# A change to a kernel

A Trainium2 kernel in raw Bass. Each change is traced through the code before it is run; then its result is given, and at the end why.

## The inputs

From the reference program:

~~~python
kernel_name = 'mk_gnn_preln_d2_gnn_r8_32d1f5'
~~~

The reference program's inputs, by name, type and shape:

~~~text
x: float32 [12500, 128]
src: int32 [200000]
dst: int32 [200000]
edge_type_4: int32 [200000]
edge_weight: float32 [200000]
L0_gnn_W1: float32 [4, 128, 128]
L0_gnn_root1: float32 [128, 128]
L0_gnn_b1: float32 [128]
L0_gnn_W2: float32 [4, 128, 128]
L0_gnn_root2: float32 [128, 128]
L0_gnn_b2: float32 [128]
L1_gnn_W: float32 [128, 128]
L1_gnn_b: float32 [128]
~~~

## The kernel

This version passes the check below. Parts that the changes do not touch are left out, as marked.

~~~python
import concourse.bass as bass
from concourse import mybir
from contextlib import ExitStack
P = 128
CG = 4
UG = 4
UC = CG * UG
RING = 4
NSLOT = RING * UC
W = 48
XR = 4
BT = 7
# ... lines 13 to 17 left out
def build(nc, x, src, dst, etype, weight, W1, root1, b1, W2, root2, b2, W3, b3, out):
# ... lines 19 to 24 left out
    RD = R * D
    NT = -(-N // P)
    last_rows = N - (NT - 1) * P
    ACC = max(NT * P, N + W)
    C = -(-E // P)
    tail_edges = E - (C - 1) * P
    NG = -(-C // CG)
    NU = -(-NG // UG)
    NI = -(-NU // RING)
    last_units = NU - (NI - 1) * RING
    last_chunks = C - (NU - 1) * UC
# ... lines 36 to 39 left out
    RAW = RING * UG
    WIN = max(2 * UC * RW, 4 * CT * P)
# ... lines 42 to 44 left out
    assert NT % BT == 0 and RING == XR
    assert D == P and RD == 512 and NU == NT and NT % 2 == 0 and last_units == 2 and NI > 4
    assert NG <= 512 and MB >= 4 and CT > 1 and NSLOT <= P and NG > (NU - 1) * UG + 2
# ... lines 48 to 52 left out
    with ctx:
        def sb(name, shape, dt=fp32):
            return ctx.enter_context(nc.sbuf_tensor(name, shape, dt))
        def sem(name):
            return ctx.enter_context(nc.semaphore(name))
# ... lines 58 to 62 left out
        base_f = sb("base_f", [P, NG])
        base_i = sb("base_i", [1, NG], i32)
        first_node = sb("first_node", [P, NU * UG])
        idx = sb("idx", [P, NSLOT], i32)
        rows = sb("rows", [P, NSLOT, D])
        win = sb("win", [P, WIN])
        wide = win[:, 0:2 * UC * RW].rearrange("p (a c w) -> p a c w", a=2, w=RW)
        window = win[:, 0:NSLOT * W].rearrange("p (s w) -> p s w", w=W)
        gwindow = win[:, 0:RD]
        lists = [win[:, a * CT * P:(a + 1) * CT * P] for a in range(4)]
        sums = sb("sums", [P, 2, UG, RW])
        x_rows = sb("x_rows", [P, XR, D])
        h_rows = sb("h_rows", [P, XR, D])
        hT = sb("hT", [P, 2, P])
        tile_T = sb("tile_T", [P, 2, P])
        st = sb("st", [P, 2, RD])
        gagg = st[:, 0, :]
        first_f = st[:, 1, 0:P]
# ... lines 81 to 99 left out
        bank = [ctx.enter_context(nc.psum_tensor(f"bank{k}", [P, 512], fp32)) for k in range(8)]
        list_ps, first_ps, base_ps, w3_ps, ext_ps, extg_ps = bank[4:8], bank[3], bank[0], bank[5], bank[6], bank[7]
        half_ps, mix_ps, wide_ps, own0_ps, turn_ps = bank[0:4], bank[4], bank[5], bank[6], bank[7]
        own_ps = turn_ps[:, P:2 * P]
        agg_ps, fin_ps, end_ps = bank[0:4], bank[4:6], bank[7]
        HC = UC // 2
        iota_ps = bank[6][:, 0:W]
        match_ps = bank[6][:, 64:64 + HC * W].rearrange("p (c w) -> p c w", w=W)
        s_first, s_first_f, s_first_t = sem("s_first"), sem("s_first_f"), sem("s_first_t")
        s_list = [sem(f"s_list{k}") for k in range(4)]
        s_weights = sem("s_weights")
        s_const, s_const_d = sem("s_const"), sem("s_const_d")
        s_cast_a, s_cast_d = sem("s_cast_a"), sem("s_cast_d")
        s_turned = sem("s_turned")
        s_copied_d, s_copied_a = sem("s_copied_d"), sem("s_copied_a")
        s_base, s_base_c = sem("s_base"), sem("s_base_c")
        s_ext, s_ext_t, s_ext_b, s_extg = sem("s_ext"), sem("s_ext_t"), sem("s_ext_b"), sem("s_extg")
        s_flag = sem("s_flag")
        s_w3, s_w3c = sem("s_w3"), sem("s_w3c")
        s_clear = sem("s_clear")
# ... lines 120 to 126 stand in the diff
            sem(n) for n in ("s_stats", "s_mv", "s_std", "s_rstd", "s_shift", "s_norm", "s_tab"))
        s_wide, s_half, s_sums, s_mix = (sem(n) for n in ("s_wide", "s_half", "s_sums", "s_mix"))
        s_hturn, s_hT, s_own0, s_own0_add = (sem(n) for n in ("s_hturn", "s_hT", "s_own0", "s_own0_add"))
        s_prep, s_fin, s_fin_a, s_fin_d = (sem(n) for n in ("s_prep", "s_fin", "s_fin_a", "s_fin_d"))
        s_own, s_own_sb, s_zero = sem("s_own"), sem("s_own_sb"), sem("s_zero")
        s_load = [sem(f"s_load{k}") for k in range(2)]
        s_hload = [sem(f"s_hload{k}") for k in range(2)]
        s_x, s_tabled = [sem(f"s_x{b}") for b in range(NB)], [sem("s_tabled_a"), sem("s_tabled_b")]
        s_stored = [sem("s_stored0"), sem("s_stored1")]
        s_gidx, s_grow = sem("s_gidx"), sem("s_grow")
        s_gs, s_gwindow, s_gagg, s_gagg_sb, s_gmix, s_gacc = (
            sem(n) for n in ("s_gs", "s_gwindow", "s_gagg", "s_gagg_sb", "s_gmix", "s_gacc"))
        def wait(eng, s, v):
            if isinstance(v, int) and v <= 0:
                return
            eng.wait_ge(s, v)
        def hold(eng, at=None):
            if not isinstance(at, int):
                eng.sem_inc(s_hold)
        def first(b, n):
            return isinstance(b, int) and b < n
        def units(unit, first_unit=0):
            for u in range(first_unit, NU):
                unit(u // RING, u % RING)
        def fours(eng, tile):
            for v in range(XR):
                tile(v, v, 0)
            with eng.Fori(1, NT // XR) as i:
                for v in range(XR):
                    tile(i * XR + v, v, i)
            for v in range(NT % XR):
                tile(NT // XR * XR + v, v, NT // XR)
        def groups_of(u):
            return range(UG) if not isinstance(u, int) else range(min(UG, NG - u * UG))
        def chunks_of(u):
            return UC if not isinstance(u, int) else min(UC, C - u * UC)
        def group_chunks(u, q):
# ... lines 164 to 173 stand in the diff
            return len(range(s, NT // 2, 2))
        def stored_by(r, s, n):
            return 16 * ((0, NT // 2, NT // 2 + pairs_of(s))[r] + n)
        def loaded_by(t, n):
            return 16 * (n + 1 + (isinstance(t, int) and t >= NT - 2))
        def x_loads(s):
            return 16 * (pairs_of(s) + ((NT // 2 - 1) % 2 == s))
        def fin_of(t, s):
            return end_ps if isinstance(t, int) and t == NT - 1 else fin_ps[s]
        def wide_of(t):
            return half_ps[t - (NT - 2)] if isinstance(t, int) and t >= NT - 2 else wide_ps
        def block(b):
            return acc[:, b * BT * P:(b + 1) * BT * P].rearrange("p (t d) -> p t d", d=D)
        def block_parts(b):
            if b < NB - 1:
                return [(0, BT, P)]
            return [(0, BT - 1, P), (BT - 1, BT, last_rows)]
        ZB = EARLY
        TURNS = (1, 2, 0, 3)
        TABLED = [16 * sum(len(block_parts(b)) for b in bs) for bs in (range(ZB), range(ZB, NB))]
# ... lines 194 to 197 left out
        def _(eng):
# ... lines 199 to 223 left out
            def load_pair(to, fr, t, signal):
                s = t % XR
# ... lines 226 to 232 left out
            for t in range(0, XR, 2):
                load_pair(x_rows, x, t, s_load)
# ... lines 235 to 250 left out
            for t in range(0, XR, 2):
                load_pair(h_rows, table0, t, s_hload)
            for t in range(NT):
                eng.wait_ge(s_fin_a, t + 1)
                eng.dma_start(table1[t * P:(t + 1) * P, :], st[:, t % 2, :]).then_inc(s_stored[t % 2], 16)
                if t % 2 == 1 and t - 1 + XR < NT:
                    eng.wait_ge(s_own, t + 1)
                    load_pair(x_rows, x, t - 1 + XR, s_load)
                    load_pair(h_rows, table0, t - 1 + XR, s_hload)
            for t in range(0, NT, 2):
                s = t // 2 % 2
                eng.wait_ge(s_fin_a, t + (NT + 2))
                eng.wait_ge(s_fin_d, t + 2)
                eng.dma_start(table2[t * P:(t + 2) * P, :].rearrange("(a p) d -> p a d", p=P),
                              st[:, s, :].rearrange("p (a d) -> p a d", a=2)).then_inc(s_stored[s], 16)
            def load_x2(t):
                s = t % XR
                eng.dma_start(x_rows[:, s:s + 2, :], table2[t * P:(t + 2) * P, D:2 * D].rearrange("(a p) d -> p a d", p=P)
                              ).then_inc(s_load[s // 2], 16)
            for s in range(2):
                eng.wait_ge(s_stored[s], stored_by(2, s, 0))
            eng.wait_ge(s_own, NT)
            for t in range(0, XR, 2):
                load_x2(t)
            for t in range(0, NT, 2):
                s = t // 2 % 2
                if t < NT - 2:
                    eng.wait_ge(s_fin_d, t + (NT + 2))
                    eng.dma_start(out[t * P:(t + 2) * P, :].rearrange("(a p) d -> p a d", p=P),
                                  st[:, s, 0:2 * D].rearrange("p (a d) -> p a d", a=2)).then_inc(s_stored[s], 16)
                else:
                    for k in range(2):
                        n = tile_rows(t + k)
                        eng.wait_ge(s_fin_d, t + k + (NT + 1))
                        eng.dma_start(out[(t + k) * P:(t + k) * P + n, :], st[0:n, s, k * D:(k + 1) * D]).then_inc(s_stored[s], 16)
                if t + XR < NT:
                    load_x2(t + XR)
            for s in range(2):
                eng.wait_ge(s_stored[s], stored_by(2, s, x_loads(s) // 16))
        @program.gpsimd
        def _(eng):
            eng.memset(ident[:, :], 0.0).then_inc(s_const, 1)
            eng.wait_ge(s_const, 1)
            eng.affine_select(out=ident[:, :], in_=ident[:, :], compare_op=ALU.not_equal, fill=1.0,
                              base=0, pattern=[[-1, P]], channel_multiplier=1).then_inc(s_const, 1)
            eng.iota(iota[:, :], [[1, RD]], base=0, channel_multiplier=0,
                     allow_small_or_imprecise_dtypes=True).then_inc(s_const, 1)
            eng.iota(first_node[:, :], [[P, NU], [0, UG]], base=0, channel_multiplier=0,
                     allow_small_or_imprecise_dtypes=True).then_inc(s_const, 1)
            def gather(table, slot, signal):
                eng.indirect_dma_start(
                    out=rows[:, slot, :], out_offset=None, in_=table[:, :],
                    in_offset=bass.IndirectOffsetOnAxis(ap=idx[:, slot:slot + 1], axis=0)).then_inc(signal, 16)
            def gather_unit(table, r, i, v):
                u = i * RING + v
                eng.wait_ge(s_idx, u + (r * NU + 1))
# ... lines 307 to 313 stand in the diff
            narrow = eng.value_load(flag[0:1, 0:1], min_val=0, max_val=1)
            def table_ready(r):
                if r == 0:
                    for k in range(2):
                        eng.wait_ge(s_tabled[k], TABLED[k])
                else:
                    for s in ((1, 0) if r == 1 else (0, 1)):
                        eng.wait_ge(s_stored[s], stored_by(r, s, 0))
            def fast(r):
                table_ready(r)
                units(lambda i, v: gather_unit(gathered[r], r, i, v), first_unit=0 if r else RING)
            def general(r):
                table_ready(r)
                with eng.Fori(0, C) as c:
                    eng.wait_ge(s_gidx, c + (r * C + 1))
                    hold(eng)
                    gather(gathered[r], 0, s_grow)
            with eng.If(narrow == 1):
# ... lines 332 to 339 stand in the diff
        @program.scalar
        def _(eng):
            def root_of_var(e, p, n):
                eng.wait_ge(s_mv, e + 1)
                eng.activation(std[:, p, 0:n], mv[:, p, 0:n, 1], ACT.Sqrt, bias=eps[:, 0:1]).then_inc(s_std, 1)
            def normalise(out_rows, in_rows, p, k):
                n = out_rows.shape[0]
                return eng.activation(out_rows, in_rows, ACT.Relu, bias=shift[0:n, p, k:k + 1], scale=rstd[0:n, p, k:k + 1])
            def table_rows(b, last):
                if b < last:
                    root_of_var(b + 1, (b + 1) % 2, BT)
                eng.wait_ge(s_shift, b + 1)
                for lo, hi, n in block_parts(b):
                    for t in range(lo, hi):
                        a = block(b)[0:n, t, :]
                        ins = normalise(a, a, b % 2, t)
                ins.then_inc(s_tab, 1)
            eng.wait_ge(s_const_d, N_CONST_D)
            root_of_var(0, 0, BT)
# ... lines 359 to 361 left out
            eng.activation(lists[0][:, 0:full], lists[0][:, 0:full].bitcast(i32), ACT.Copy)
            part = lists[0][0:C - full, full:full + P]
            eng.activation(part, part.bitcast(i32), ACT.Copy).then_inc(s_cast_a, 1)
            table_rows(EARLY - 1, EARLY - 1)
            def copy_lists(a):
                for t in range(MB):
                    n = TURNS.index(a) * MB + t
                    w = min(512, C - t * 512)
                    eng.wait_ge(s_turned, n + 1)
                    eng.activation((type_col if a == 0 else w_col)[:, t * 512:t * 512 + w], list_ps[n % 4][:, 0:w],
                                   ACT.Copy).then_inc(s_copied_a, 1)
            copy_lists(0)
            copy_lists(3)
            root_of_var(EARLY, EARLY % 2, BT)
            for b in range(EARLY, NB):
                table_rows(b, NB - 1)
            def clear_early():
                eng.wait_ge(s_tabled[0], TABLED[0])
                eng.memzero(acc[:, 0:ZB * BT * P]).then_inc(s_zero, 1)
            eng.wait_ge(s_weights, 16 * N_WEIGHTS)
            eng.wait_ge(s_flag, 1)
# ... lines 383 to 426 stand in the diff
                    u = i * RING + v
                    for q in range(UG):
                        n = group_chunks(u, q) if first(u, RING) else 0
                        g, p = u * UG + q, q % 2
                        if n:
                            root_of_var(NB + g, p, n)
                        if q == 0 and not first(u, 3):
                            finish0(u - 3, (v - 3) % 2, i * 2 + (v - 3) // 2)
                        if q < 2 and not first(u, 1):
                            sums_out(u - 1, v - 1, q, 2)
                        if q == 2:
                            own_turned(u, v % 2)
                        if n:
                            eng.wait_ge(s_shift, NB + g + 1)
                            for k in range(n):
                                slot = rows[:, v * UC + q * CG + k, :]
                                ins = normalise(slot, slot, p, k)
                            ins.then_inc(s_norm, 1)
                        if q == 2 and u == 1:
# ... lines 446 to 452 stand in the diff
                sums_out(NU - 1, NU - 1, 1, NG - (NU - 1) * UG - 2)
                wide_out(NT - 3, (NT - 3) % 2, (NT - 3) // 2)
                eng.wait_ge(s_acc, NG)
                eng.wait_ge(s_own0_add, NT)
                prep(0, NT - 2, (NT - 2) % 2)
                eng.wait_ge(s_own, NT - 2)
                prep(0, NT - 1, (NT - 1) % 2)
                own_out(NT - 3)
                for t in range(NT - 2, NT):
                    wide_out(t, t % 2, t // 2)
                for t in range(NT - 2, NT):
                    own_out(t)
            def fast(r):
                def unit(i, v):
                    u = i * RING + v
                    if r == 1 and not first(u, 2):
                        finish1(u - 2, (u - 2) % XR, (u - 2) // XR, NB + RAW)
                    if not first(u, 1):
                        eng.wait_ge(s_acc, u * UG + (r * NG + UG) if not isinstance(u, int) else r * NG + min(u * UG + UG, NG))
# ... lines 472 to 476 left out
            def general(r):
                if r == 0:
                    clear_early()
                    with eng.Fori(0, C) as c:
                        with eng.Fori(0, NT) as v:
                            event = c * NT + v + 1
                            eng.wait_ge(s_gagg, event)
                            eng.activation(gagg, agg_ps[0][:, :], ACT.Copy).then_inc(s_gagg_sb, 1)
                eng.wait_ge(s_gacc, (r + 1) * C * NT)
                def tile(t, v, i):
                    s = v % 2
                    if r == 0:
                        own_turned(t, s)
                        eng.wait_ge(s_own0_add, t + 1)
# ... lines 491 to 493 left out
                    elif r == 1:
# ... lines 495 to 504 left out
        def _(eng):
# ... lines 506 to 512 left out
            for n in range(4 * MB):
                a, t4 = TURNS[n // MB], n % MB
                if n == 3 * MB:
                    eng.wait_ge(s_const_d, N_CONST_D)
                    eng.wait_ge(s_copied_d, 2 * MB)
                    eng.matmul(base_ps[:, 0:NG], row0[:, :], key_col[:, 0:C:CG], start=True, stop=True).then_inc(s_base, 1)
# ... lines 519 to 522 left out
                for t in range(4 * t4, min(4 * t4 + 4, CT)):
                    k = min(P, C - t * P)
                    ins = eng.transpose(list_ps[n % 4][:, (t % 4) * P:(t % 4) * P + k], lists[a][0:k, t * P:(t + 1) * P],
                                        ident[0:k, 0:k])
                ins.then_inc(s_turned, 1)
            eng.wait_ge(s_copied_a, 2 * MB)
            eng.wait_ge(s_ext, 1)
            eng.transpose(ext_ps[0:5, 0:P], ext[:, :], ident[:, :]).then_inc(s_ext_t, 1)
            eng.wait_ge(s_ext_b, 1)
            eng.matmul(extg_ps[:, 0:5], extb[:, :], ident[0:5, 0:5], start=True, stop=True).then_inc(s_ext_t, 1)
            eng.wait_ge(s_weights, 16 * N_WEIGHTS)
            eng.transpose(w3_ps[:, 0:P], W3s[:, :], ident[:, :])
            eng.matmul(w3_ps[:, P:P + D], row0[:, :], b3z[:, :], start=True, stop=True).then_inc(s_w3, 1)
            eng.wait_ge(s_base_c, 1)
            eng.wait_ge(s_w3c, 1)
            eng.wait_ge(s_flag, 1)
            narrow = eng.value_load(flag[0:1, 0:1], min_val=0, max_val=1)
            def mix(rhs, w):
                for k in range(R):
                    ins = eng.matmul(mix_ps[:, 0:w], W1s[:, k, :], rhs(k), start=(k == 0), stop=(k == R - 1))
# ... lines 543 to 557 stand in the diff
            def own_in(t, s, x_slot):
                wait(eng, s_own_sb, t)
                eng.matmul(own_ps, root2s[:, :], tile_T[:, s, :], start=True, stop=False)
                eng.matmul(own_ps, x_rows[:, x_slot, :], ident[:, :], start=False, stop=True).then_inc(s_own, 1)
            def finish0(t, s, x_slot):
                wide_in(t, s)
                own_in(t, s, x_slot)
            def finish(r, t, s):
                eng.wait_ge(s_prep, t + (r * NT + 1))
# ... lines 567 to 577 stand in the diff
                    eng.matmul(fin_of(t, s)[:, 0:D], tile_T[:, s, :], W3T[:, :], start=True, stop=True).then_inc(s_fin, 1)
# ... lines 579 to 585 stand in the diff
                    for q in range(UG):
                        h = q // 2
# ... lines 588 to 602 stand in the diff
                                    ins.then_inc(s_begun, 1)
# ... lines 604 to 612 stand in the diff
                    if not first(u, 2):
                        finish0(u - 2, v % 2, (v - 2) % XR)
                units(unit)
                for t in range(NT - 2, NT):
                    wide_in(t, t % 2)
                for t in range(NT - 2, NT):
                    own_in(t, t % 2, t % XR)
# ... lines 620 to 633 stand in the diff
                                ins.then_inc(s_begun, 1)
                        if q == groups_of(u)[-1]:
                            ins.then_inc(s_agg, 1)
                        if q == 1 and not first(u, 2):
                            finish(r, u - 2, v % 2)
                if r == 1:
                    eng.wait_ge(s_sums, 2 * NU)
                    eng.wait_ge(s_fin_a, NT)
                units(unit)
                for t in range(NT - 2, NT):
                    finish(r, t, t % 2)
            def general(r):
                with eng.Fori(0, C) as c:
                    eng.wait_ge(s_grow, c * 16 + (r * C * 16 + 16))
                    hold(eng)
                    with eng.Fori(0, NT) as v:
                        event = c * NT + v + (r * C * NT + 1)
                        eng.wait_ge(s_gwindow, event)
                        if r == 0:
                            eng.matmul(agg_ps[0][:, :], rows[:, 0, :], gwindow, start=True, stop=True).then_inc(s_gagg, 1)
# ... lines 654 to 657 left out
                def tile(t, v, i):
                    if r == 0:
                        own_turn(i, t, v)
# ... lines 661 to 674 left out
        def _(eng):
# ... lines 676 to 688 left out
            for u in range(RING):
                eng.tensor_copy(idx[:, u * UC:(u + 1) * UC], first_ps[:, u * UC:(u + 1) * UC]).then_inc(s_idx, 1)
# ... lines 691 to 727 left out
            eng.tensor_copy(base_i[0:1, :], base_ps[0:1, 0:NG])
            link(eng.tensor_copy(base_f[:, :], base_ps[:, 0:NG]))
            eng.sem_inc(s_base_c)
            eng.wait_ge(s_copied_d, 2 * MB)
            gf = C // CG
            cf = gf * CG
            eng.wait_ge(s_const, 4)
            link(eng.tensor_tensor(first_node[:, 0:NG], base_f[:, :], first_node[:, 0:NG], ALU.subtract))
            eng.tensor_reduce(ext[:, 4:5], first_node[:, 0:NG], axis=AX, op=ALU.min)
            link(eng.tensor_tensor(
                rel[:, 0:cf].rearrange("p (g j) -> p g j", j=CG), key_col[:, 0:cf].rearrange("p (g j) -> p g j", j=CG),
                base_f[:, 0:gf].unsqueeze(2).to_broadcast([P, gf, CG]), ALU.subtract))
# ... lines 740 to 770 left out
            for b in range(EARLY, NB):
                table_stats(b)
                if b > EARLY:
                    scale_and_shift(b - 1, (b - 1) % 2, BT)
            scale_and_shift(NB - 1, (NB - 1) % 2, BT)
            eng.wait_ge(s_w3, 1)
            eng.tensor_copy(W3T[:, :], w3_ps[:, 0:P])
            eng.tensor_copy(b3row[:, :], w3_ps[:, P:P + D]).then_inc(s_w3c, 1)
            def clear_rest():
                eng.wait_ge(s_tabled[1], TABLED[1])
                eng.memset(acc[:, ZB * BT * P:ACC], 0.0).then_inc(s_zero, 1)
            eng.wait_ge(s_flag, 1)
            narrow = eng.value_load(flag[0:1, 0:1], min_val=0, max_val=1)
            def codes():
                link(eng.scalar_tensor_tensor(out=code_col[:, :], in0=src_col[:, :], scalar=float(R), in1=type_col[:, :],
                                              op0=ALU.mult, op1=ALU.add))
            def bases(u, n):
                return nc.values_load_multi_w_load_instructions(
                    base_i[0:1, bass.ds(u * UG, n)], engines=(mybir.EngineType.DVE,), min_val=0, max_val=N - 1,
# ... lines 790 to 800 stand in the diff
                eng.wait_ge(s_fin, t + (NT + 1))
                mean_and_var(t + events, s, [fin_of(t, s)[:, 0:D]])
                eng.wait_ge(s_stored[v // 2], n * 16 + stored_by(1, 0, 0))
                eng.tensor_tensor(st[:, v // 2, s * 2 * D + D:s * 2 * D + 2 * D], fin_of(t, s)[:, 0:D], b3row[:, :], ALU.add).then_inc(s_fin_d, 1)
                eng.tensor_copy(columns(t), zeros[:, :]).then_inc(s_zero, 1)
                scale_and_shift(t + events, s, 1)
            def finish1_last(events):
                t = NT - 2
                h = t // 2 % 2
                eng.wait_ge(s_fin, t + (NT + 2))
                mean_and_var(t + events, 0, [fin_of(t + k, k)[:, 0:D] for k in range(2)])
                eng.wait_ge(s_stored[h], t // XR * 16 + stored_by(1, 0, 0))
                for k in range(2):
                    eng.tensor_tensor(st[:, h, k * 2 * D + D:k * 2 * D + 2 * D], fin_of(t + k, k)[:, 0:D], b3row[:, :],
                                      ALU.add).then_inc(s_fin_d, 1)
# ... lines 816 to 826 stand in the diff
                    eng.wait_ge(s_own_sb, NT)
                elif r == 2:
                    eng.wait_ge(s_zero, NT + 2)
            def table_rows(to, fr, r):
                if r == 2:
                    return eng.tensor_scalar(to, fr, 2.0, None, ALU.mult)
                return eng.tensor_copy(to, fr)
            def take_idx(code, c, v, n, r=0):
                table_rows(idx[:, v * UC:v * UC + n], code[:, bass.ds(c, n)], r).then_inc(s_idx, 1)
            def first_round():
                def adds(u, v, w):
                    base = bases(u, w)
                    if first(u, 1):
# ... lines 840 to 846 stand in the diff
                    u = i * RING + v
                    for q in range(UG):
                        n = group_chunks(u, q) if q in groups_of(u) else 0
# ... lines 850 to 861 stand in the diff
                                                        sw_col[:, bass.ds(c, 1)], ALU.is_equal, ALU.mult)
                            ins.then_inc(s_wide, 1)
                            if raw:
                                scale_and_shift(NB + g, p, n)
                        if q == 1 and not first(u, 1) and (not isinstance(u, int) or u + RING - 1 < NU):
                            eng.wait_ge(s_half, u * 2)
# ... lines 868 to 874 stand in the diff
                        codes()
                units(unit)
                adds(NU - 1, NU - 1, NG - (NU - 1) * UG)
                eng.wait_ge(s_acc, NG)
                add_own0(NT - 1)
            def fast(r):
                code, wt = (code_col, sw_col) if r < 2 else (src_col, w_col)
                def weigh(c, v, h, n, u):
                    lo, n = h * HC, min(HC, n - h * HC)
                    slots = window[:, v * UC + lo:v * UC + lo + n, :]
                    part = u * 2 + ((r - 1) * 2 * NU + h + 1)
                    wait(eng, s_window, part - 1)
                    eng.tensor_tensor(match_ps[:, 0:n, :], iota_ps.unsqueeze(1).to_broadcast([P, n, W]),
                                      rel[:, bass.ds(c + lo, n)].unsqueeze(2).to_broadcast([P, n, W]),
                                      ALU.is_equal).then_inc(s_eq, 1)
                    eng.wait_ge(s_eq, part)
                    eng.tensor_tensor(slots, match_ps[:, 0:n, :],
                                      wt[:, bass.ds(c + lo, n)].unsqueeze(2).to_broadcast([P, n, W]),
                                      ALU.mult).then_inc(s_window, 1)
                if r == 1:
                    eng.wait_ge(s_half, 2 * NU)
                    eng.wait_ge(s_own0_add, NT)
                    link(eng.tensor_copy(iota_ps, iota[:, 0:W]))
                for u in range(RING):
                    take_idx(code, u * UC, u, UC, r)
                for u in range(RING):
                    for h in range(2):
                        weigh(u * UC, u, h, UC, u)
                sums_ready(r)
                def unit(i, v):
                    u = i * RING + v
# ... lines 906 to 921 stand in the diff
                    else:
                        finish2(t, v, n)
                units(unit)
# ... lines 925 to 930 stand in the diff
                code, weights = ((src_col, sw_col), (code_col, sw_col), (src_col, w_col))[r]
                if r == 0:
                    codes()
                    eng.wait_ge(s_clear, 1)
                    clear_rest()
                    eng.wait_ge(s_zero, 2)
                sums_ready(r)
                pre, per = 3, 8 if r == 0 else 2
                with eng.Fori(0, C) as c:
                    start, at, wt, ty, ok, key = (gtmp[:, k:k + 1] for k in range(6))
                    done = c * (NT * per + pre) + (0, C * (NT * 8 + 3), C * (NT * 10 + 6))[r]
                    table_rows(idx[:, 0:1], code[:, bass.ds(c, 1)], r).then_inc(s_gidx, 1)
                    eng.memset(start, 0.0).then_inc(s_gs, 1)
                    eng.tensor_copy(wt, weights[:, bass.ds(c, 1)]).then_inc(s_gs, 1)
                    eng.tensor_scalar(ty, type_col[:, bass.ds(c, 1)], float(P), 1.0, ALU.mult, ALU.add).then_inc(s_gs, 1)
                    with eng.Fori(0, NT) as v:
                        event = c * NT + v + (r * C * NT + 1)
                        so_far = done + v * per + pre
                        eng.wait_ge(s_gs, so_far)
# ... lines 950 to 970 left out
                def tile(t, v, i):
                    if r == 0:
                        add_own0(t)
                    elif r == 1:
# ... lines 975 to 1005 left out
~~~

## The check

Each version is built for the chip and then run in the instruction-level simulator with its race detector on. The run must end, and the outputs must be finite and agree with the reference within bounds. A version can fail by a data race, a semaphore race, a deadlock, NaN or inf, wrong values, a read of memory that it has not written, or a refusal by the build. The simulator fills memory that was never written with NaN and refuses most reads of bytes that still belong to an earlier tile.

## Change 1, to the kernel above

~~~diff
--- before.py
+++ after.py
@@ -120,7 +120,8 @@
         s_step = sem("s_step")
         s_hold = sem("s_hold")
         s_idx, s_eq, s_window = sem("s_idx"), sem("s_eq"), sem("s_window")
-        s_row = [sem(f"s_row{k}") for k in range(NSLOT)]
+        s_row = [sem(f"s_row{k}") for k in range(NSLOT // 2)]
+        s_tail = [sem(f"s_tail{k}") for k in range(last_chunks)]
         s_agg, s_acc = sem("s_agg"), sem("s_acc")
         s_begun = sem("s_begun")
         s_stats, s_mv, s_std, s_rstd, s_shift, s_norm, s_tab = (
@@ -164,10 +165,15 @@
             return CG if not isinstance(u, int) else min(CG, C - (u * UG + q) * CG)
         def columns(t, n=1):
             return acc[:, bass.ds(t * P, n * P)]
-        def row_base(r, slot):
-            v, k = divmod(slot, UC)
-            last = v < last_units - 1 or (v == last_units - 1 and k < last_chunks)
-            return 16 * r * (NI - 1 + last)
+        def rows_signal(u, k):
+            return s_tail[k] if u == NU - 1 else s_row[(u % RING * UC + k) // 2]
+        def wait_rows(eng, r, u, k):
+            if u == NU - 1:
+                eng.wait_ge(s_tail[k], 16 * (r + 1))
+            elif k % 2 == 0:
+                v = u % RING
+                per_round = NI if v < last_units - 1 else NI - 1
+                eng.wait_ge(s_row[(v * UC + k) // 2], 32 * (r * per_round + u // RING + 1))
         def paced(r, u, k):
             return k % CG == 1 and (r > 0 or u >= SETTLED)
         def pairs_of(s):
@@ -307,7 +313,7 @@
                 for k in range(chunks_of(u)):
                     if paced(r, u, k):
                         eng.wait_ge(s_begun, u * UG + k // CG + (r * NG + 1 - LEAD))
-                    gather(table, v * UC + k, s_row[v * UC + k])
+                    gather(table, v * UC + k, rows_signal(u, k))
             for v in range(RING):
                 gather_unit(x, 0, 0, v)
             eng.wait_ge(s_flag, 1)
@@ -332,8 +338,8 @@
                 for r in range(3):
                     fast(r)
             with eng.Else():
-                for k in range(NSLOT):
-                    eng.wait_ge(s_row[k], 16)
+                for k in range(NSLOT // 2):
+                    eng.wait_ge(s_row[k], 32)
                 eng.sem_inc(s_clear)
                 for r in range(3):
                     general(r)
@@ -383,44 +389,48 @@
             narrow = eng.value_load(flag[0:1, 0:1], min_val=0, max_val=1)
             def own_turned(t, s):
                 eng.wait_ge(s_hturn, t + 1)
-                wait(eng, s_own0, t - 1)
                 eng.activation(hT[:, s, :], turn_ps[:, 0:P], ACT.Copy).then_inc(s_hT, 1)
             def prep(r, t, s):
-                wait(eng, s_fin, t + (r * NT - 1))
+                if not isinstance(t, int):
+                    wait(eng, s_fin, t + (r * NT - 1))
                 hold(eng, t)
                 if r == 0:
                     eng.activation(tile_T[:, s, :], columns(t), ACT.Relu, bias=b1s[:, 0:1]).then_inc(s_prep, 1)
                 else:
                     eng.activation(tile_T[:, s, :], columns(t), ACT.Copy).then_inc(s_prep, 1)
             def wide_out(t, s, n):
+                wait(eng, s_stored[s], n * 16)
                 eng.wait_ge(s_fin, t + 1)
-                wait(eng, s_stored[s], n * 16)
                 eng.activation(st[:, s, :], wide_of(t)[:, :], ACT.Copy).then_inc(s_fin_a, 1)
             def own_out(t):
                 eng.wait_ge(s_own, t + 1)
                 hold(eng, t)
                 eng.activation(columns(t), own_ps, ACT.Identity, bias=b2s[:, 0:1]).then_inc(s_own_sb, 1)
             def finish0(t, s, n):
-                wide_out(t, s, n)
+                if not isinstance(t, int):
+                    wide_out(t, s, n)
+                    own_out(t)
+                    return
                 own_out(t)
+                wait(eng, s_stored[s], n * 16)
+                eng.activation(st[:, s, :], wide_of(t)[:, :], ACT.Copy).then_inc(s_fin_a, 1)
             def finish1(t, v, n, events):
                 s = v % 2
                 root_of_var(t + events, s, 1)
                 eng.wait_ge(s_shift, t + (events + 1))
-                eng.wait_ge(s_stored[v // 2], n * 16 + stored_by(1, 0, 0))
+                if not isinstance(t, int):
+                    eng.wait_ge(s_stored[v // 2], n * 16 + stored_by(1, 0, 0))
                 normalise(st[:, v // 2, s * 2 * D:s * 2 * D + D], fin_of(t, s)[:, 0:D], s, 0).then_inc(s_fin_a, 1)
             def finish1_last(events):
                 t = NT - 2
                 h = t // 2 % 2
                 root_of_var(t + events, 0, 2)
                 eng.wait_ge(s_shift, t + (events + 1))
-                eng.wait_ge(s_stored[h], t // XR * 16 + stored_by(1, 0, 0))
                 for k in range(2):
                     normalise(st[:, h, k * 2 * D:k * 2 * D + D], fin_of(t + k, k)[:, 0:D], 0, k).then_inc(s_fin_a, 1)
             def first_round():
                 def sums_out(u, v, h, w):
                     eng.wait_ge(s_half, u * 2 + (h + 1))
-                    wait(eng, s_mix, u - 1)
                     eng.activation(sums[:, v % 2, 2 * h:2 * h + w, :].rearrange("p g w -> p (g w)"),
                                    half_ps[v % 2 * 2 + h][:, 0:w * RW], ACT.Copy).then_inc(s_sums, 1)
                 def unit(i, v):
@@ -446,7 +456,6 @@
                             clear_early()
                         if q == UG - 1 and not first(u, 2):
                             eng.wait_ge(s_acc, u * UG)
-                            eng.wait_ge(s_own0_add, u - 1)
                             prep(0, u - 2, v % 2)
                 units(unit)
                 sums_out(NU - 1, NU - 1, 0, 2)
@@ -543,15 +552,17 @@
                 return ins
             def own_turn(i, t, slot):
                 eng.wait_ge(s_hload[slot // 2], loaded_by(t, i))
-                wait(eng, s_own_sb, t - 2)
+                if not isinstance(t, int):
+                    wait(eng, s_own_sb, t - 2)
                 eng.transpose(turn_ps[:, 0:P], h_rows[:, slot, :], ident[:, :]).then_inc(s_hturn, 1)
             def own0(t, s):
                 eng.wait_ge(s_hT, t + 1)
-                wait(eng, s_own0_add, t)
+                if not isinstance(t, int) or t == NT - 1:
+                    wait(eng, s_own0_add, t)
                 eng.matmul(own0_ps[:, 0:P], root1s[:, :], hT[:, s, :], start=True, stop=True).then_inc(s_own0, 1)
             def wide_in(t, s):
                 eng.wait_ge(s_prep, t + 1)
-                if not isinstance(t, int) or t < NT - 2:
+                if not isinstance(t, int):
                     wait(eng, s_fin_a, t)
                 eng.matmul(wide_of(t)[:, :], tile_T[:, s, :], W2s[:, :, :].rearrange("p r d -> p (r d)"),
                            start=True, stop=True).then_inc(s_fin, 1)
@@ -567,11 +578,13 @@
                 if r == 1 and first(t, 2):
                     eng.wait_ge(s_fin_a, NT)
                     eng.wait_ge(s_acc, NG)
-                elif r == 1:
-                    eng.wait_ge(s_fin_a, t + (NT - 1))
                 elif first(t, 2):
                     eng.wait_ge(s_fin_a, 2 * NT)
-                wait(eng, s_fin_d, t + ((r - 1) * NT - 1))
+                    wait(eng, s_fin_d, t + (NT - 1))
+                elif not isinstance(t, int):
+                    if r == 1:
+                        eng.wait_ge(s_fin_a, t + (NT - 1))
+                    eng.wait_ge(s_fin_d, t + ((r - 1) * NT - 1))
                 if r == 1:
                     eng.transpose(fin_of(t, s)[:, 0:D], tile_T[:, s, :], ident[:, :]).then_inc(s_fin, 1)
                 else:
@@ -579,7 +592,6 @@
             def first_round():
                 def mix_unit(u, v, w):
                     eng.wait_ge(s_sums, u * 2 + 2)
-                    wait(eng, s_acc, u * UG)
                     mix(lambda k: sums[:, v % 2, 0:w, k * W:(k + 1) * W], w * W).then_inc(s_mix, 1)
                 def unit(i, v):
                     u = i * RING + v
@@ -588,15 +600,20 @@
                         if q in groups_of(u):
                             n = group_chunks(u, q)
                             g = u * UG + q
-                            eng.wait_ge(s_wide, g + 1)
-                            if q % 2 == 0:
-                                wait(eng, s_sums, u * 2 + (h - 3))
-                            if first(u, RING):
-                                eng.wait_ge(s_norm, g + 1)
+                            raw = first(u, RING)
                             for k in range(n):
-                                if not first(u, RING):
-                                    slot = v * UC + q * CG + k
-                                    eng.wait_ge(s_row[slot], i * 16 + (row_base(0, slot) + 16))
+                                if not raw:
+                                    wait_rows(eng, 0, u, q * CG + k)
+                                if k == 0 and (raw or g == RING * UG):
+                                    eng.wait_ge(s_wide, g + 1)
+                                    if q % 2 == 0:
+                                        wait(eng, s_sums, u * 2 + (h - 3))
+                                    if raw:
+                                        eng.wait_ge(s_norm, g + 1)
+                                if k == 1 and not raw and g < NG - 1:
+                                    eng.wait_ge(s_wide, g + 2)
+                                if k == n - 1 and not raw and q % 2 == 1 and g < NG - 1:
+                                    eng.wait_ge(s_sums, (u + (q == 3)) * 2 + ((h + 1) % 2 - 3))
                                 ins = eng.matmul(half_ps[v % 2 * 2 + h][:, q % 2 * RW:(q % 2 + 1) * RW], rows[:, v * UC + q * CG + k, :],
                                                  wide[:, v % 2, q * CG + k, :], start=(k == 0), stop=(k == n - 1))
                                 if k == 0:
@@ -604,9 +621,9 @@
                             if q % 2 == 1 or q == groups_of(u)[-1]:
                                 ins.then_inc(s_half, 1)
                         if q == 1:
-                            own_turn(i, u, v)
                             if not first(u, 1):
                                 mix_unit(u - 1, v - 1, UG)
+                            own_turn(i, u, v)
                     own0(u, v % 2)
                     if u == NU - 1:
                         mix_unit(u, v, NG - u * UG)
@@ -620,14 +637,17 @@
             def fast(r):
                 def unit(i, v):
                     u = i * RING + v
-                    eng.wait_ge(s_window, u * 2 + ((r - 1) * 2 * NU + 2))
-                    if not first(u, RING) or r > 1:
-                        eng.wait_ge(s_acc, u * UG + (r * NG - (RING - 1) * UG) if not first(u, RING) else r * NG)
+                    if u < RING:
+                        if r > 1:
+                            eng.wait_ge(s_acc, r * NG)
+                        eng.wait_ge(s_window, u * 2 + ((r - 1) * 2 * NU + 2))
                     for q in groups_of(u):
                         n = group_chunks(u, q)
                         for k in range(n):
                             slot = v * UC + q * CG + k
-                            eng.wait_ge(s_row[slot], i * 16 + (row_base(r, slot) + 16))
+                            wait_rows(eng, r, u, q * CG + k)
+                            if k == 1 and q == UG - 1 and RING - 1 <= u < NU - 1:
+                                eng.wait_ge(s_window, u * 2 + ((r - 1) * 2 * NU + 4))
                             ins = eng.matmul(agg_ps[v][:, q * W:(q + 1) * W], rows[:, slot, :], window[:, slot, :],
                                              start=(k == 0), stop=(k == n - 1))
                             if k == 0:
@@ -790,11 +810,13 @@
                     skip_runtime_bounds_check_because="the lists name nodes of the graph alone")[1]
             def add(r, g, base, sums_ps):
                 a = acc[:, bass.ds(base, W)]
-                wait(eng, s_acc, g + r * NG)
+                if r > 0 or g % UG or g < RING * UG:
+                    wait(eng, s_acc, g + r * NG)
                 eng.tensor_tensor(a, a, sums_ps, ALU.add).then_inc(s_acc, 1)
             def add_own0(t):
                 a = columns(t)
-                eng.wait_ge(s_own0, t + 1)
+                if not isinstance(t, int) or t == NT - 1:
+                    eng.wait_ge(s_own0, t + 1)
                 eng.tensor_tensor(a, a, own0_ps[:, 0:P], ALU.add).then_inc(s_own0_add, 1)
             def finish1(t, v, n, events):
                 s = v % 2
@@ -816,11 +838,18 @@
                 scale_and_shift(t + events, 0, 2)
                 for k in range(2):
                     eng.tensor_copy(columns(t + k), zeros[:, :]).then_inc(s_zero, 1)
+            def stored_out(t):
+                h = t % XR // 2
+                eng.wait_ge(s_stored[h], t // XR * 16 + stored_by(2, h, 0))
+            def loaded_x2(t):
+                h = t % XR // 2
+                eng.wait_ge(s_load[h], t // XR * 16 + (x_loads(h) + 16))
             def finish2(t, v, n):
                 h, s = v // 2, v % 2
                 eng.wait_ge(s_fin, t + (2 * NT + 1))
-                eng.wait_ge(s_stored[h], n * 16 + stored_by(2, h, 0))
-                eng.wait_ge(s_load[h], n * 16 + (x_loads(h) + 16))
+                if not isinstance(t, int):
+                    eng.wait_ge(s_stored[h], n * 16 + stored_by(2, h, 0))
+                    eng.wait_ge(s_load[h], n * 16 + (x_loads(h) + 16))
                 eng.tensor_tensor(st[:, h, s * D:(s + 1) * D], fin_of(t, s)[:, 0:D], x_rows[:, v, :], ALU.add).then_inc(s_fin_d, 1)
             def sums_ready(r):
                 if r == 1:
@@ -840,7 +869,9 @@
                         clear_rest()
                         eng.wait_ge(s_zero, 2)
                     eng.wait_ge(s_mix, u + 1)
-                    wait(eng, s_own0_add, u)
+                    if first(u, RING) or u == NU - 1:
+                        wait(eng, s_own0_add, u)
+                        wait(eng, s_acc, u * UG)
                     for q in range(w):
                         add(0, u * UG + q, base[q], mix_ps[:, q * W:(q + 1) * W])
                 def unit(i, v):
@@ -850,12 +881,19 @@
                         g, p = u * UG + q, q % 2
                         raw = n if first(u, RING) else 0
                         if raw:
-                            for k in range(n):
-                                eng.wait_ge(s_row[v * UC + q * CG + k], 16)
+                            for k in range(0, n, 2):
+                                wait_rows(eng, 0, u, q * CG + k)
                             mean_and_var(NB + g, p, [rows[:, v * UC + q * CG + k, :] for k in range(n)])
                         if n:
                             if q == 0 and not first(u, 2):
                                 eng.wait_ge(s_half, u * 2 - 2)
+                            if q == 1 and not first(u, RING):
+                                eng.wait_ge(s_own0_add, u - 1)
+                            if q == 2 and not first(u, 1):
+                                eng.wait_ge(s_own0, u)
+                            if q == 3 and not first(u, 1):
+                                eng.wait_ge(s_acc, u * UG)
+                                add_own0(u - 1)
                             for k in range(n):
                                 c = u * UC + (q * CG + k)
                                 ins = eng.tensor_scalar(wide[:, v % 2, q * CG + k, :], iota[:, 0:RW], key0[:, bass.ds(c, 1)],
@@ -868,7 +906,7 @@
                             take_idx(src_col, u * UC + (RING - 1) * UC, (v - 1) % RING, chunks_of(u + RING - 1))
                         if q == 2 and not first(u, 1):
                             adds(u - 1, v - 1, UG)
-                        if q == 3 and not first(u, 1):
+                        if q == 3 and not n:
                             eng.wait_ge(s_acc, u * UG)
                             add_own0(u - 1)
                     if u == 2 * RING:
@@ -906,16 +944,20 @@
                     ahead = not isinstance(u, int) or u + RING < NU
                     n = chunks_of(u + RING) if ahead else 0
                     c = u * UC + RING * UC
+                    if r == 2 and u > 1 and u % 2 == 0:
+                        stored_out(u - 2)
+                    elif r == 2 and 1 <= u < NT - 1:
+                        loaded_x2(u - 1)
                     base = bases(u, len(groups_of(u)))
                     if not first(u, 2):
                         finish(u - 2, (u - 2) % XR, (u - 2) // XR)
                     eng.wait_ge(s_agg, u + ((r - 1) * NU + 1))
+                    if ahead:
+                        take_idx(code, c, v, n, r)
                     for q in groups_of(u):
                         add(r, u * UG + q, base[q], agg_ps[v][:, q * W:(q + 1) * W])
-                        if ahead and q == 0:
-                            take_idx(code, c, v, n, r)
-                        if ahead and q in (1, 2):
-                            weigh(c, v, q - 1, n, u + RING)
+                        if ahead and q % 2 == 1:
+                            weigh(c, v, q // 2, n, u + RING)
                 def finish(t, v, n):
                     if r == 1:
                         finish1(t, v, n, NB + RAW)
@@ -925,6 +967,7 @@
                 if r == 1:
                     finish1_last(NB + RAW)
                 else:
+                    stored_out(NT - 2)
                     for t in range(NT - 2, NT):
                         finish2(t, t % XR, t // XR)
             def general(r):
~~~

### Trace

1. The diff, hunk by hunk.
- `s_row`: one semaphore per two slots; new `s_tail` per chunk of the last unit.
- `row_base` becomes `rows_signal` and `wait_rows`.
- Gathers signal through `rows_signal`; the `Else` branch waits for 32.
- ScalarE: waits dropped in `own_turned`, `prep`, `finish1`, `finish1_last` and `sums_out`; `finish0` reordered (`hT`, `tile_T`, `st`, `sums`, banks 5 and 7).
- TensorE: waits dropped in `own_turn`, `own0`, `wide_in`, `finish` and `mix_unit`; round 0 and `fast` wait earlier (banks 0-7, `wide`, `window`).
- VectorE: waits dropped or moved in `add`, `add_own0` and `adds`; `finish2` loses its waits to `stored_out` and `loaded_x2`; `take_idx` and `weigh` move (`idx`, `window`, `st`, `x_rows`).

2. `units` is a Python loop, so `u` and `t` are ints on the fast path and each `not isinstance(..., int)` wait vanishes there. `last_units == 2`, so NU = 4(NI-1)+2. Slots of v = 0 are used NI times a round; those of v = 1 are used NI-1 times outside the tail, as are v = 2 and 3. `per_round` agrees. Unit 0 waits for 32 and unit 4 for 64. Can increments of unit 4 help meet the wait of unit 0? Its gathers need `s_idx`, raised by `take_idx` after `s_half` or `s_agg` of the earlier unit, which follows the row wait. For raw units VectorE itself waits for 32 first. Only the full sum of two DMAs is awaited. The tail waits 16, 32, 48. This closes.

3. Pacing: the wait for k = 0 now also needs gather k = 1, held by `u * UG + k // CG + (r * NG + 1 - LEAD)`. With LEAD at least 1, earlier groups satisfy it. LEAD's value is left out.

4. PE round 0. Is bank 7 free for `own_turn(u)` while ScalarE reads `own_ps`? `mix_unit(u - 1)` now comes first and waits for `s_sums` = 2u, raised by `sums_out(u - 1, ..., 1)`, which ScalarE issues after `finish0(u - 3)`. ScalarE is strict FIFO, so that read is done. `own0(u)` needs `add_own0(u - 1)` finished: VectorE now issues it before the q = 3 wide build, and PE waits for that build through `s_wide`. `t == NT - 1` keeps its explicit wait.

5. `mix_unit(u)` overwrites bank 4 after `adds(u - 1)`. At unit u+1 PE has seen `s_wide` from VectorE's unit u+1, later than those adds. The last one, `mix_unit(NU - 1)`, sits after `own0(NT - 1)`, whose wait for `s_own0_add` NT-1 follows `adds(NU - 2)`, even if q = 3 has no group. `wide_in(t)` waits on `s_prep`; prep(0, u-2) follows ScalarE's read of tile u-3. These close.

6. Early waits: at g, k = 1 PE needs `s_wide` g+2. For q = 2 that is the q = 3 build, behind `adds(u - 1)`, which needs `s_mix` u, issued at q = 1. For q = 3 it is the next unit's q = 0 build, which needs `s_half` = 2u, already met. The early `s_sums` values, 2u-2 after q = 1 and 2u-1 after q = 3, equal the old ones; ScalarE reaches them needing only `finish0(u - 3)` from PE's unit u-1. No cycle.

7. ScalarE: `hT` slot reuse follows `s_hturn`, which PE raises after own0(t-2). `tile_T` reuse in prep(0, u-2) follows `own_out(u - 3)`, so own_in(u-4) is done. `own_out(t)` waits for `s_own`, later on PE than wide_in(t), so the copy from `wide_of(t)` needs no `s_fin`. `sums` reuse follows `s_half` of a unit after the old mix. In `finish1`, VectorE waits for `s_stored` before `scale_and_shift` raises `s_shift`, which ScalarE awaits. These close.

8. VectorE adds, round 0: the first add of unit u' ≥ 4 skips its own wait, but unit u' at q = 3 waited for `s_acc` 4u', and unit u'+1 at q = 1 waits for `s_own0_add` u'. Prep's dropped `s_own0_add` wait is covered by `s_acc` u*UG, raised after that wait.

9. PE in `fast`: `s_acc` for unit u ≥ 4 is replaced by `s_window` 2u+2 taken in unit u-1. The h = 1 `weigh` for unit u follows `add` q = 3 of unit u-4, so `agg_ps[v]` is free. Later `finish` calls need tile t-2's readers; `s_prep` follows `s_acc` of a later unit, as far as the printed wait shows (the prep lines are left out). `take_idx` before the adds follows `s_agg`, so the old gathers have read `idx`.

10. `finish2` in round 2 reads `x_rows[:, v, :]` and writes `st`. With ints both its waits vanish, so the hoisted ones must cover every pair. `stored_out(u - 2)` runs at even u > 1, and `stored_out(NT - 2)` is added at the tail. `loaded_x2(u - 1)` runs under `elif r == 2 and 1 <= u < NT - 1` at odd u. u = 1 waits for pair 0, used at units 2 and 3; u = 3 waits for pair 2. NT is even, so the largest odd u below NT-1 is NT-3, which waits for pair NT-4. The last unit is u = NU-1 = NT-1, odd and excluded. Who then waits for pair NT-2?

11. The tail is `stored_out(NT - 2)` followed directly by `finish2(t, t % XR, t // XR)` for NT-2 and NT-1, with no `s_load` wait. SP issues `load_x2(NT - 2)` in its trip t = NT-6, after issuing that pair's output store. `stored_out(NT - 2)` waits for stores of the same half, the latest being pair NT-6. That store precedes the load on the queue, so its completion says nothing of the load.

12. Could another semaphore order it? The load raises only `s_load[h]`, last awaited in that half for pair NT-6, one load less. `s_fin` comes from PE, which does not touch `x_rows` in round 2. The Trainium skill's DMA page says the ordering available is the completion semaphore and that queue position is no substitute. So the DMA write to `x_rows` slots (NT-2)%4 and the next one is unordered with two VectorE reads.

13. Weighing: the row pairing and the other removals close on printed lines. The missing load wait holds on every schedule as a missing order, though the load may often land early and leave values right. The race detector should report SBUF `x_rows` in round 2, provided the fast branch runs. The forecast is a data race.

Verdict before the run: it fails with a data race (chance of passing: 8 in 100).

### Result

The version failed with a data race.

~~~text
RaceCondition: Single-core race (core 0)
READ(x_rows) without proper synchronization with prior op WRITE(x_rows) that updates s_load0 to 816, but this READ only waited on s_load0 >= 800. The prior op is SDMA packets on HWDGE queue of SP (qSPDynamicHW) engines 0,1,2,3,4,5,6,7,8,9,10,11,12,13,14,15 (#397 on engine 0).
Prior Instruction I-759 :  SP DMACopy out=[dt.float32@x_rows_set:[[512, 128], [128, 2], [1, 128]]] in=[dt.float32@table2_set+3145856:[[256, 128], [32768, 2], [1, 128]]] queue=qSPDynamicHW mode=Copy oob_is_err=True cce_op=AluOpType.bypass single_packet=False ant_dge_precooked=True  update:S[s_load0]+=16
Current Instruction I-44876 : DVE TensorTensor wait:S[s_fin]>=293 out=[dt.float32@st_set:[[1024, 128], [1, 128]]] in=[dt.float32@bank4_set:[[512, 128], [1, 128]], dt.float32@x_rows_set:[[512, 128], [1, 128]]] op=AluOpType.add  update:S[s_fin_d]++1
~~~

## Trying a fix

Steps 10 to 12 found this. `s_fin` 293 is tile 96 of NT = 98. `s_load0` 800 is the wait of `loaded_x2(92)`, while the load of pair 96 raises it to 816. The tail needs `loaded_x2(NT - 2)`.

~~~diff
--- before.py
+++ after.py
@@ -969,4 +969,5 @@
                 else:
                     stored_out(NT - 2)
+                    loaded_x2(NT - 2)
                     for t in range(NT - 2, NT):
                         finish2(t, t % XR, t // XR)
~~~

For t = 96 the added wait is 24 * 16 + 416 + 16 = 816, the full count of the last load, and it covers both tiles of the pair. SP issues that load once pair 92 is finished, before the tail, so no cycle arises. The reported read was already in the last two tiles of the last round, which leaves little room for a hidden fault. The general branch is the remaining risk. Chance of passing: 93 in 100.

The patched version passed the check.

The run confirms that the missing load wait was the only fault the check finds; the patched version was not run on a chip. The patch cures the fault with no excess order: the wait sits directly before the two reads that need it and gives up nothing of the change. The guard `1 <= u < NT - 1` is another place to mend, since admitting the last unit would serve the same pair. No hunk was tested alone. The added line stands in `fast(r)` and it turned the failure into a pass, so these runs took the fast branch; nothing printed shows that the general branch was run. `fours` hands a plain int `t` to its first four tiles and to its last `NT % XR` tiles, and `finish2` with an int `t` no longer waits for `s_stored` or `s_load`. The lines with which VectorE's `general` would call it are left out, and a pass of the fast branch does not settle whether the general branch lost an order it needs.

## Why change 1 failed

Before the change, `finish2` itself waited for `s_load[h]` before each read of `x_rows`, the last pair included. The deciding rule is the Trainium skill's DMA page: the ordering available is the full completion increment, not queue position. On a chip nothing orders the read after the DMA's landing, so stale `x_rows` values are possible there too; not run.

The trace in hindsight. Steps 10 to 12 decided it. Step 6 is too narrow in its "only": `sums_out(u - 1, ..., 0)` also waits for `s_half` 2u-1, which PE raises in unit u-1, though its "No cycle" stands. Step 13 overstates in saying that the other removals close on printed lines: step 3 rested on the unprinted value of `LEAD`, and step 9 on left-out prep lines. The patched version, which adds only the load wait, passed the check, so in the simulator both doubts close. Step 13 also speaks of all the other removals, while step 2 had looked at int tiles on the fast path alone; the general branch was not traced. No second fault showed.

To carry over. When a wait is moved out of a per-tile routine into an earlier loop trip that covers pairs, list the trip that serves each pair, the last pair included, and check its guard admits that trip.
